# A change to a kernel

A Trainium2 kernel in raw Bass. Each change is traced through the code before it is run; then its result is given, and at the end why.

## The inputs

From the reference program:

~~~python
kernel_name = 'mk_seq_postln_d2_jaxref_r8_d08b66'
~~~

The reference program's inputs, by name, type and shape:

~~~text
L0_attn_x: float32 [2, 1024, 256]
L0_attn_w_qkv: float32 [768, 256]
L0_attn_w_proj: float32 [256, 256]
L0_attn_b_proj: float32 [256]
L0_ffn_router_w: float32 [16, 256]
L0_ffn_expert_bias: float32 [16]
L0_ffn_gate_proj: float32 [16, 256, 224]
L0_ffn_up_proj: float32 [16, 256, 224]
L0_ffn_down_proj: float32 [16, 224, 256]
L1_attn_wq: float32 [256, 3072]
L1_attn_wkv_a: float32 [256, 128]
L1_attn_wkv_b: float32 [64, 4096]
L1_attn_wo: float32 [2048, 256]
L1_attn_kv_norm_scale: float32 [64]
L1_ffn_wq_gate: int32 [704, 256]
L1_ffn_s_gate: float32 [704]
L1_ffn_wq_up: int32 [704, 256]
L1_ffn_s_up: float32 [704]
L1_ffn_wq_down: int32 [256, 704]
L1_ffn_s_down: float32 [256]
~~~

## The kernel

This version passes the check below. Parts that the changes do not touch are left out, as marked.

~~~python
from contextlib import ExitStack
import numpy as np
import concourse.bass as bass
from concourse import mybir
F32 = mybir.dt.float32
F32R = mybir.dt.float32r
BF16 = mybir.dt.bfloat16
I32 = mybir.dt.int32
U32 = mybir.dt.uint32
ALU = mybir.AluOpType
ACT = mybir.ActivationFunctionType
AX_X = mybir.AxisListType.X
P = 128
B, S, C = 2, 1024, 256
# ... lines 15 to 22 left out
E, TOPK, I = 16, 4, 224
# ... lines 24 to 31 left out
QT = S // P
# ... lines 33 to 38 left out
    at, n = {}, 0
    for name, width in (("ident", P), ("cos", QT * ROPE), ("sin", QT * ROPE), ("before", P), ("iota", P), ("headmask", P),
                        ("late_q", P), ("late_k", P), ("late_cols", P), ("row", 1)):
        at[name] = (n, n + width)
# ... lines 43 to 54 left out
    at, _, n = const_columns()
# ... lines 56 to 93 left out
        self.sem, self.engine, self.n = sem, engine, 0
# ... lines 95 to 386 left out
        at = slice(g * self.group, (g + 1) * self.group)
# ... lines 388 to 419 left out
        earlier = m.sb("earlier", [P, NT + 1, E])
# ... lines 421 to 519 left out
                nc.tensor.matmul(rank_ps, cst["before"], flat, start=True, stop=True)
# ... lines 521 to 870 left out
class Latent:
# ... lines 872 to 911 left out
    def project(self, pe, tiles=range(QT)):
        pe.wait_ge(self.loaded, 32)
        for t in tiles:
            for k in range(KC):
                mm = self.nc.tensor.matmul(self.raw_ps[t // self.GT][:, t % self.GT * P:(t % self.GT + 1) * P],
                                           self.x_own[:, k, t * P:(t + 1) * P], self.wkva[:, k, :],
                                           start=k == 0, stop=k == KC - 1)
            if t % self.GT == self.GT - 1:
                mm.then_inc(self.raw_mm, 1)
# ... lines 921 to 985 left out
def phase_collect(nc, bank, cst, power, sums, z, x_tok, xT, x_hl, latent_of, cst_turned, turned_in, turned_loaded):
    with Memory(nc, "collect") as m:
# ... lines 988 to 997 left out
        latent = latent_of(m, 0)
        with nc.Block() as block:
# ... lines 1000 to 1066 left out
            def _(pe):
# ... lines 1068 to 1084 left out
                latent.project(pe, range(GT))
                turn(1)
                pe.wait_ge(xT_sb, OWN * KC)
                latent.project(pe, range(GT, QT))
# ... lines 1089 to 1177 left out
        both = m.sb("both", [P, WIDE])
# ... lines 1179 to 1428 left out
                    c = n * QC + k
                    cols = slice(chunk(k)[1] * WIDE, (chunk(k)[1] + 1) * WIDE)
                    dve.wait_ge(q_mm, c + 1)
                    if n:
                        dve.wait_ge(rot_sb, c - 1)
                    for i, o in ((LORA + 32, LORA), (LORA, LORA + 32)):
                        nc.vector.tensor_tensor(crossed(n, k)[o:o + 32], q_bank(n, k)[i:i + 32], sin[i:i + 32, cols], ALU.mult)
                    if n:
                        dve.wait_ge(q_lo_sb, c - 1)
                    nc.vector.tensor_tensor(rotated(n, k), q_bank(n, k), cos[:, cols], ALU.mult).then_inc(sin_sb, 1)
                def peaks(n, y):
                    t, h, part, _, w, diagonal = pieces[y]
                    half, whole = (peak[:, n % 2, a, t // 2, h, t % 2:t % 2 + 1] for a in range(2))
                    ps = piece_ps[y % 2][:, 0:w]
                    dve.wait_ge(max_mm, n * NP + y + 1)
                    if diagonal:
                        if part:
                            dve.wait_ge(peak_sb, n * NP + y - 1)
                        nc.vector.tensor_tensor_reduce(ps, ps, bf["late_wide"][:, WIDE - w:WIDE], 1.0, half if part else MASKED,
                                                       ALU.add, ALU.max, whole).then_inc(peak_sb, 1)
                    else:
                        nc.vector.tensor_reduce(half, ps, AX_X, ALU.max).then_inc(peak_sb, 1)
                def invert(e, half):
                    cols = slice(half * P, (half + 1) * P)
                    dve.wait_ge(sums_sb, e + 1)
                    if e >= 2 and half == 0:
                        dve.wait_ge(o_sb, e - 1)
                    nc.vector.reciprocal(rden[:, e % 2, cols], den[:, e % 2, cols]).then_inc(rden_sb, 1)
                def beside(item):
                    kind, n, v = item
                    if kind == "query":
                        rope(n, v)
                    else:
                        peaks(n, v)
                dve.wait_ge(turned_loaded, 16)
                dve.wait_ge(clear_sb, 3)
                for item in opening:
                    beside(item)
                for u in range(STEPS):
                    n, x, _, _ = at(u)
                    for item in aside(n, x):
                        beside(item)
                    if x in INVERT_AT:
                        i, half = INVERT_AT[x]
                        if n * NB + i >= 0:
                            invert(n * NB + i, half)
def phase_output(nc, name, bank, cst, power, x_tok, oT, last_den, vo, b, latent_of=None, x_hl=None, quantised=None):
    with Memory(nc, name) as m:
        z = x_tok
        norm = LayerNorm(nc, m, z, x_tok, power, b * QT, QT, 2)
        y_mm, z_sb, x_mm, hi_sb, lo_sb = (m.sem(n) for n in ("y_mm", "z_sb", "x_mm", "hi_sb", "lo_sb"))
        GT = 4
        units = [(g, k) for g in range(NT // GT) for k in range(KC)] if x_hl is not None else []
        early = len(units) // B
        x_ps = [bank[:, 4 + n, :] for n in range(4)]
        latent = latent_of(m, b + 1) if latent_of else None
        y_ps = [bank[:, n, 0:C] for n in range(4)]
        o_hl = m.sb("o_hl", [P, 2, 2, PAIRS, P], F32R)
        o_hi_sb, o_lo_sb = m.sem("o_hi_sb"), m.sem("o_lo_sb")
        rden = m.sb("rden", [P, 2, P])
        rden_sb, divided = m.sem("rden_sb"), m.sem("divided")
        LATE = 2
        PASSES = ((0, 0), (0, 1), (1, 0))
        with nc.Block() as block:
            @block.sync
            def _(sp):
                if latent:
                    latent.load(sp)
                if quantised:
                    quantised.load(sp)
            @block.tensor
            def _(pe):
                def turn(n):
                    g, k = units[n]
                    if n >= 4:
                        pe.wait_ge(lo_sb, n - 3)
                    for i in range(GT):
                        t = g * GT + i
                        if t >= QT:
                            pe.wait_ge(norm.x_sb, t - QT + 1)
# ... lines 1509 to 1520 stand in the diff
                    pe.wait_ge(o_hi_sb, t + 1)
                    for i, (os, vs) in enumerate(PASSES):
                        if os:
                            pe.wait_ge(o_lo_sb, t + 1)
                        for n in range(PAIRS):
                            mm = nc.tensor.matmul(y_ps[t % 4], o_hl[:, t % 2, os, n, :], vo[:, vs, n, :],
                                                  start=i == 0 and n == 0, stop=i == len(PASSES) - 1 and n == PAIRS - 1)
                    mm.then_inc(y_mm, 1)
                for n in range(early, len(units)):
                    turn(n)
            @block.scalar
            def _(act):
                def o_high(t):
                    if t >= 2:
                        act.wait_ge(y_mm, t - 1)
                    if t >= QT - LATE:
                        act.wait_ge(divided, t - QT + LATE + 1)
                    nc.scalar.copy(o_hl[:, t % 2, 0], oT[:, :, t * P:(t + 1) * P]).then_inc(o_hi_sb, 1)
                def high(n):
                    g, k = units[n]
                    act.wait_ge(x_mm, n + 1)
                    nc.scalar.copy(x_hl[:, 0, k, g * WIDE:(g + 1) * WIDE], x_ps[n % 4]).then_inc(hi_sb, 1)
                for t in range(2):
                    o_high(t)
                for n in range(early):
                    high(n)
                if latent:
# ... lines 1548 to 1554 stand in the diff
            @block.gpsimd
            def _(pool):
                def o_low(t):
                    pool.wait_ge(o_hi_sb, t + 1)
                    nc.gpsimd.tensor_tensor(o_hl[:, t % 2, 1], oT[:, :, t * P:(t + 1) * P], o_hl[:, t % 2, 0].bitcast(F32),
                                            ALU.subtract).then_inc(o_lo_sb, 1)
                if latent:
                    latent.make_ones(pool)
                for t in range(2):
                    o_low(t)
                if latent:
                    latent.rms(pool)
                for t in range(2, QT):
                    o_low(t)
                    if t % 2:
                        norm.deviations(pool, (t - 3) // 2)
                norm.deviations(pool, norm.groups - 1)
            @block.vector
            def _(dve):
                def low(n):
                    g, k = units[n]
                    dve.wait_ge(hi_sb, n + 1)
                    at = slice(g * WIDE, (g + 1) * WIDE)
                    nc.vector.tensor_tensor(x_hl[:, 1, k, at], x_ps[n % 4], x_hl[:, 0, k, at].bitcast(F32),
                                            ALU.subtract).then_inc(lo_sb, 1)
                for n in range(LATE):
                    own = oT[:, PAIRS - 1, S - (LATE - n) * P:S - (LATE - n - 1) * P]
                    nc.vector.reciprocal(rden[:, n % 2, :], last_den[:, n * P:(n + 1) * P]).then_inc(rden_sb, 1)
                    dve.wait_ge(rden_sb, n + 1)
                    nc.vector.tensor_tensor(own, own, rden[:, n % 2, :], ALU.mult).then_inc(divided, 1)
                if latent:
                    latent.begin(dve)
                    for g in range(latent.G):
                        latent.copy_raw(dve, g)
                    latent.finish_rows(dve)
# ... lines 1590 to 1596 stand in the diff
                    if latent and t in (5, 6):
                        latent.input_rest(dve, t - 5)
                    dve.wait_ge(y_mm, t + 1)
                    nc.vector.tensor_tensor(z[:, b * QT + t, :], y_ps[t % 4], x_tok[:, b * QT + t, :],
                                            ALU.add).then_inc(z_sb, 1)
                    if quantised and t == 3:
                        quantised.shift(nc, dve)
                    if t % 2:
                        dve.wait_ge(z_sb, t + 1)
                        norm.statistics(dve, t // 2)
                        if t >= 2:
                            norm.normalise(dve, t // 2 - 1)
                norm.normalise(dve, QT // 2 - 1)
                for n in range(early, len(units)):
                    low(n)
class QuantisedWeights:
    def __init__(self, m, xT, gateT_in, upT_in, downT_in, s_gate_in, s_up_in, s_down_in):
        self.scale_ins = s_gate_in, s_up_in, s_down_in
        self.ins = gateT_in, upT_in, downT_in
        self.gate_up = xT.rearrange("p k t -> p (k t)")[:, 0:2 * KC * HID].rearrange("p (a k n) -> p a k n", a=2, k=KC
                                                                                     ).bitcast(I32)
        self.down = m.sb("raw_down", [P, len(HT), C], I32)
        self.w = m.sb("w", [P, 2, KC, HID], F32R)
        self.w_down = m.sb("w_down", [P, len(HT), C], F32R)
        self.s_gate = m.sb("s_gate", [P, len(HT)])
        self.s_up = m.sb("s_up", [P, len(HT)])
        self.s_down = m.sb("s_down", [P, C])
        self.loaded, self.w_sb, self.scales = m.sem("raw_loaded"), m.sem("w_sb"), m.sem("scales")
    def shift(self, nc, dve):
        dve.wait_ge(self.loaded, 16 * 6)
        whole = HID // P
        rest = HT[whole][1]
        for dst, src in ((self.w[:, 0], self.gate_up[:, 0]), (self.w[:, 1], self.gate_up[:, 1]),
                         (self.w_down[:, 0:whole, :], self.down[:, 0:whole, :]),
                         (self.w_down[0:rest, whole, :], self.down[0:rest, whole, :])):
            nc.vector.tensor_scalar(dst, src, -ZERO_POINT, None, ALU.add).then_inc(self.w_sb, 1)
    def load(self, sp):
        gateT_in, upT_in, downT_in = self.ins
        whole = HID // P * P
        for a, src in enumerate((gateT_in, upT_in)):
            for k in range(KC):
                sp.dma_start(self.gate_up[:, a, k, :], src[k * P:(k + 1) * P, :]).then_inc(self.loaded, 16)
        sp.dma_start(self.down[:, 0:HID // P, :], downT_in[0:whole, :].rearrange("(n p) c -> p n c", p=P)
                     ).then_inc(self.loaded, 16)
        sp.dma_start(self.down[0:HID - whole, HID // P, :], downT_in[whole:HID, :]).then_inc(self.loaded, 16)
        s_gate_in, s_up_in, s_down_in = self.scale_ins
        for vec, dst in ((s_gate_in, self.s_gate), (s_up_in, self.s_up)):
            for n, (h0, hw) in enumerate(HT):
                sp.dma_start(dst[0:hw, n:n + 1], vec[h0:h0 + hw].unsqueeze(1)).then_inc(self.scales, 16)
        sp.dma_start(self.s_down[:], s_down_in.partition_broadcast(P)).then_inc(self.scales, 16)
def phase_feed_forward(nc, bank, x_hl, x_tok, power, quantised, out):
    NHT = len(HT)
    with Memory(nc, "ffn") as m:
        w, down = quantised.w, quantised.w_down
        s_gate, s_up, s_down, scales = quantised.s_gate, quantised.s_up, quantised.s_down, quantised.scales
        gate = m.sb("gated", [P, 2, WIDE])
        hid = m.sb("hid", [P, 2, WIDE])
        hid_hl = m.sb("hid_hl", [P, 2, 2, NHT, WIDE], F32R)
        scaled = m.sb("scaled", [P, 2, C])
        z = x_tok
        norm = LayerNorm(nc, m, z, x_tok, power, 0, NT, 2)
        stored = m.sem("stored")
        pad_sb = m.sem("pad_sb")
        gu_mm, gate_sb, hid_sb, hi_sb, lo_sb, y_mm, scaled_sb, z_sb = (
            m.sem(n) for n in ("gu_mm", "gate_sb", "hid_sb", "hi_sb", "lo_sb", "y_mm", "scaled_sb", "z_sb"))
        CT = WIDE // P
        FIRST_DOWN = 2
        norm_at = {ch * NHT + FIRST_DOWN + 2 * (i + 1): (ch - 1) * CT // 2 + i for ch in range(1, NCH) for i in range(CT // 2)}
        with nc.Block() as block:
            @block.sync
            def _(sp):
                for g in range(norm.groups):
                    sp.wait_ge(norm.x_sb, 2 * (g + 1))
                    at = slice(2 * g, 2 * (g + 1))
                    sp.dma_start(out.rearrange("(t p) c -> p t c", p=P)[:, at, :], x_tok[:, at, :]).then_inc(stored, 16)
                sp.wait_ge(stored, 16 * norm.groups)
            @block.tensor
            def _(pe):
                def gate_up(ch, n):
                    h0, hw = HT[n]
                    x = ch * NHT + n
                    if x >= 2:
                        pe.wait_ge(hid_sb, x - 1)
                    for a in range(2):
                        for i in range(2 * KC):
                            part, k = divmod(i, KC)
                            mm = nc.tensor.matmul(bank[0:hw, 2 * (x % 2) + a, :], w[:, a, k, h0:h0 + hw],
                                                  x_hl[:, part, k, ch * WIDE:(ch + 1) * WIDE],
                                                  start=i == 0, stop=i == 2 * KC - 1)
# ... lines 1686 to 1691 stand in the diff
                        for n, (h0, hw) in enumerate(HT):
                            if t % CT == 0:
                                pe.wait_ge(lo_sb if part else hi_sb, ch * NHT + n + 1)
                            mm = nc.tensor.matmul(bank[:, 4 + t % 4, 0:C], hid_hl[:, part, ch % 2, n, i * P:(i + 1) * P],
                                                  down[:, n, :], start=part == 0 and n == 0,
# ... lines 1697 to 1703 stand in the diff
                        if ch and 0 <= n - FIRST_DOWN < CT:
                            down_of((ch - 1) * CT + n - FIRST_DOWN)
                for t in range(NT - CT, NT):
                    down_of(t)
            @block.scalar
            def _(act):
                def high(x):
                    n, ch = x % NHT, x // NHT
                    hw = HT[n][1]
                    act.wait_ge(hid_sb, x + 1)
                    if n == 0 and ch >= 2:
                        act.wait_ge(y_mm, (ch - 1) * CT)
                    nc.scalar.copy(hid_hl[0:hw, 0, ch % 2, n, :], hid[0:hw, x % 2, :]).then_inc(hi_sb, 1)
                act.wait_ge(scales, 16 * (2 * NHT + 1))
                for x in range(NCH * NHT):
                    n = x % NHT
                    hw = HT[n][1]
                    act.wait_ge(gu_mm, x + 1)
                    if x >= 2:
                        act.wait_ge(hid_sb, x - 1)
                    nc.scalar.activation(gate[0:hw, x % 2, :], bank[0:hw, 2 * (x % 2), :], ACT.Silu,
                                         scale=s_gate[0:hw, n:n + 1]).then_inc(gate_sb, 1)
                    if x:
                        high(x - 1)
                high(NCH * NHT - 1)
            @block.gpsimd
            def _(pool):
# ... lines 1731 to 1736 stand in the diff
                    if x in norm_at:
                        norm.deviations(pool, norm_at[x])
                    pool.wait_ge(hi_sb, x + 1)
                    nc.gpsimd.tensor_tensor(hid_hl[0:hw, 1, ch % 2, n, :], hid[0:hw, x % 2, :],
                                            hid_hl[0:hw, 0, ch % 2, n, :].bitcast(F32), ALU.subtract).then_inc(lo_sb, 1)
                for g in range((NT - CT) // 2 - 1, NT // 2):
                    norm.deviations(pool, g)
            @block.vector
            def _(dve):
                def sum_of(t):
                    dve.wait_ge(y_mm, t + 1)
                    nc.vector.tensor_tensor(scaled[:, t % 2, :], bank[:, 4 + t % 4, 0:C], s_down[:],
                                            ALU.mult).then_inc(scaled_sb, 1)
                    dve.wait_ge(scaled_sb, t + 1)
                    nc.vector.tensor_tensor(z[:, t, :], scaled[:, t % 2, :], x_tok[:, t, :], ALU.add).then_inc(z_sb, 1)
                    if t % 2:
                        if t >= 2:
                            norm.normalise(dve, t // 2 - 1)
                        dve.wait_ge(z_sb, t + 1)
                        norm.statistics(dve, t // 2)
                dve.wait_ge(scales, 16 * (2 * NHT + 1))
                for ch in range(NCH):
                    for n, (h0, hw) in enumerate(HT):
                        x = ch * NHT + n
                        dve.wait_ge(gate_sb, x + 1)
                        if x >= 2:
                            dve.wait_ge(lo_sb, x - 1)
                        nc.vector.scalar_tensor_tensor(hid[0:hw, x % 2, :], bank[0:hw, 2 * (x % 2) + 1, :],
                                                       s_up[0:hw, n:n + 1], gate[0:hw, x % 2, :], ALU.mult,
                                                       ALU.mult).then_inc(hid_sb, 1)
                        if ch and 0 <= n - FIRST_DOWN < CT:
                            sum_of((ch - 1) * CT + n - FIRST_DOWN)
                for t in range(NT - CT, NT):
                    sum_of(t)
                norm.normalise(dve, NT // 2 - 1)
def program(nc, x, xT_in, wqkvT, wprojT, bproj, routerT, rbias, gate, up, down, wqT, wq, wkva, wkvbT, wo, kvscale,
            gateT, s_gate, upT, s_up, downT, s_down, table, turned_in, out):
    x_rows = nc.dram_tensor("x_rows", (T, C), F32).ap()
    wqk_rows = nc.dram_tensor("wqk_rows", (PAIRS, P, KC, 2 * P), F32).ap()
    sums = [nc.dram_tensor(f"sums{s}", (FAR + P, C), F32).ap() for s in range(2)]
    with Memory(nc, "all") as m:
        bank = m.ps("bank", [P, 8, WIDE])
        at, kept, width = const_columns()
        cst_kept = m.sb("cst", [P, kept])
        cst = {n: cst_kept[:, a:z] for n, (a, z) in at.items() if z <= kept}
        bft = m.sb("bf", [P, 8, P], BF16)
        bf = {n: bft[:, i, :] for i, n in enumerate(("ident", "less", "late_k"))}
        bf["late_cols"] = bft[:, 3:4, :].rearrange("p a m -> p (a m)")
        bf["late_wide"] = bft[:, 4:8, :].rearrange("p a m -> p (a m)")
        power = m.sb("power", [P, NT])
        x_tok = m.sb("x_tok", [P, NT, C])
        xT = m.sb("xT", [P, KC, T])
        vo = m.sb("vo", [P, 2, PAIRS, C], F32R)
        wqk_stored = m.sem("wqk_stored")
        with Memory(nc, "early") as me:
            z = me.sb("z", [P, NT, C])
            weights_loaded = me.sem("weights_loaded")
            zero = me.sb("zero", [P, C])
            router_w = me.sb("router_w", [P, KC, E])
            router_b = me.sb("router_b", [P, E])
            router_loaded, zeroed, rows_stored = (me.sem(n) for n in ("router_loaded", "zeroed", "rows_stored"))
            cst_early = me.sb("cst", [P, width - kept])
            cst_tile = (cst_kept, slice(0, kept)), (cst_early, slice(kept, width))
            cst.update({n: cst_early[:, a - kept:z - kept] for n, (a, z) in at.items() if a >= kept})
            w_gu = me.sb("w_gu", [P, E * KC * 2 * I])
            logit_ps = bank[:, 5, 0:NT * E].rearrange("p (t e) -> p t e", e=E)
            phase_linear_attention(nc, bank, cst_tile, table, cst, bf, x_tok, xT, z, x, xT_in, wqkvT, wprojT, bproj,
                                   w_gu, weights_loaded, logit_ps, gate, up, zero, sums, power, x_rows, router_w, router_b,
                                   router_loaded, routerT, rbias, zeroed, rows_stored)
            slot_row = me.sb("slot_row", [P, SLOT_TILES], I32)
            slot_far = me.sb("slot_far", [P, SLOT_TILES], I32)
            slot_w = me.sb("slot_w", [P, SLOT_TILES])
            tile_expert = me.sb("tile_expert", [1, SLOT_TILES], I32)
            w_down = me.sb("w_down", [IH, E * 2 * C])
            phase_route(nc, bank, cst, xT, logit_ps, router_b, router_loaded, slot_row, slot_far, slot_w, tile_expert,
                        z[:].rearrange("p (k t) c -> p k (t c)", k=KC), x_tok, wqk_rows, vo, wqk_stored, wqT, wq, wkvbT, wo,
                        w_down, weights_loaded, down)
            phase_experts(nc, bank, cst, w_gu, w_down, weights_loaded, 16 * (2 * E + 1), zeroed, rows_stored, x_rows,
                          sums, slot_row, slot_far, slot_w, tile_expert)
        with Memory(nc, "late") as ml:
# ... lines 1817 to 1865 left out
~~~

## The check

Each version is built for the chip and then run in the instruction-level simulator with its race detector on. The run must end, and the outputs must be finite and agree with the reference within bounds. A version can fail by a data race, a semaphore race, a deadlock, NaN or inf, wrong values, a read of memory that it has not written, or a refusal by the build. The simulator fills memory that was never written with NaN and refuses most reads of bytes that still belong to an earlier tile.

## Change 1, to the kernel above

~~~diff
--- before.py
+++ after.py
@@ -1509,12 +1509,12 @@
                         mm = nc.tensor.transpose(x_ps[n % 4][:, i * P:(i + 1) * P], x_tok[:, t, k * P:(k + 1) * P],
                                                  cst["ident"])
                     mm.then_inc(x_mm, 1)
-                if latent:
-                    latent.project(pe)
                 for n in range(early):
                     turn(n)
                 for t in range(QT):
-                    if latent and t == 3:
+                    if latent and t == 1:
+                        latent.project(pe)
+                    if latent and t == 4:
                         latent.turn(pe)
                     if t >= 4:
                         pe.wait_ge(z_sb, t - 3)
@@ -1548,7 +1548,7 @@
                     latent.highs(act)
                 for t in range(2, QT):
                     o_high(t)
-                    if latent and t == 3:
+                    if latent and t == 4:
                         latent.key_highs(act)
                 for n in range(early, len(units)):
                     high(n)
@@ -1590,7 +1590,7 @@
                 for n in range(early):
                     low(n)
                 for t in range(QT):
-                    if latent and t == 4:
+                    if latent and t == 5:
                         latent.key_rest(dve)
                     if latent and t == 2:
                         latent.weights(dve)
@@ -1686,6 +1686,8 @@
                     mm.then_inc(gu_mm, 1)
                 def down_of(t):
                     ch, i = divmod(t, CT)
+                    if t == 0:
+                        pe.wait_ge(pad_sb, 2)
                     if t >= 4:
                         pe.wait_ge(z_sb, t - 3)
                     for part in range(2):
@@ -1697,7 +1699,6 @@
                                                   stop=part == 1 and n == NHT - 1)
                     mm.then_inc(y_mm, 1)
                 pe.wait_ge(quantised.w_sb, 4)
-                pe.wait_ge(pad_sb, 2)
                 for ch in range(NCH):
                     for n in range(NHT):
                         gate_up(ch, n)
@@ -1731,6 +1732,7 @@
                 last = HT[NHT - 1][1]
                 nc.gpsimd.memset(hid_hl[last:P, :, :, NHT - 1, :].bitcast(F32), 0.0).then_inc(pad_sb, 1)
                 nc.gpsimd.memset(down[last:P, NHT - 1, :].bitcast(F32), 0.0).then_inc(pad_sb, 1)
+                pool.wait_ge(pad_sb, 2)
                 for x in range(NCH * NHT):
                     n, ch = x % NHT, x // NHT
                     hw = HT[n][1]
~~~

### Trace

**Step 1, hunks in order.**
- `phase_output` PE: `latent.project(pe)` moves from before the early turns to the top of t==1. `latent.turn(pe)` moves from t==3 to t==4. `project` touches `raw_ps`, `raw_mm` and `loaded`.
- ACT: `latent.key_highs(act)` moves from after `o_high(3)` to after `o_high(4)`.
- DVE: `latent.key_rest(dve)` moves from t==4 to t==5.
- FFN PE: `pe.wait_ge(pad_sb, 2)` leaves the head of the block and enters `down_of`, only for t==0.
- FFN Pool: `pool.wait_ge(pad_sb, 2)` is added after the two memsets.

**Step 2, project at t==1: can a wait cycle form?** DVE runs `latent.copy_raw` for all groups before its first z sum, so it depends on `raw_mm`. PE must therefore reach t==1 without DVE's z sums.
- y(0) has `if t >= 4: pe.wait_ge(z_sb, ...)`, which is inactive. It needs `o_hi_sb` 1 and `o_lo_sb` 1.
- ACT issues `o_high(0)` and `o_high(1)` before the `if latent:` part. Neither waits on `y_mm` or `divided`, since t<2.
- Pool runs `make_ones`, then `o_low(0)` and `o_low(1)`, and only then `latent.rms(pool)`. The body of `make_ones` is left out.

So y(0) finishes, project runs, and `raw_mm` rises. DVE's `copy_raw` and Pool's `rms` can then go on. For t=2, `o_high(2)` wants `y_mm` 1, which y(0) gives before project, and `o_low(2)` comes after `rms`, which lies behind project, already issued. No cycle shows.

**Step 3, project's banks.** Could project now write a bank that y or x_ps uses?
- x_ps covers banks 4..7 and is used only when `units` is non-empty. Its turn waits `norm.x_sb` at `t - QT + 1` for t>=8, which fits the phase that normalises the second batch (b=1). There `latent_of(m, b + 1)` would ask for batch 2 of B=2. Latent and x_hl therefore appear to exclude each other, though the call itself is left out. With no units, the swap of project and the early turns is empty.
- `raw_ps` itself is left out. In the old order, y(0), y(1) and y(2) followed project on PE with no printed wait on `copy_raw`. A shared bank would already have collided with DVE's reads. Now y(0) precedes project and DVE's z(0) read of bank 0 comes after `copy_raw` on its queue. Nothing printed makes `raw_ps` overlap banks 0..3.

**Step 4, turn, key_highs and key_rest one trip later.** Does the shift break a dependency?
- PE: y(3) needs `o_hi_sb` 4 and `o_lo_sb` 4, then `turn`, then y(4) with `z_sb` 1 and `o_hi_sb` 5.
- ACT: `o_high(4)` waits `y_mm` 3, then `key_highs` follows. `o_high(4)` is ahead of it, so y(4) is not held by `key_highs`.
- DVE: z(4) waits `y_mm` 5, then t==5 starts with `key_rest`. Should `key_highs` wait for part of `key_rest`, DVE gets there: y(4) needs only `o_high(4)` and `o_low(4)`.
- Pool: `o_low(5)` waits `o_hi_sb` 6, which follows `key_highs`, with no demand from `key_rest`. `deviations(0)` after `o_low(3)` needs statistics of z(0) and z(1), which precede t==5 on DVE.

All three moved by one together, so their relative order is the old one. `key_rest` still precedes `input_rest(dve, 0)` within t==5. The last trips t=6,7 are unchanged. The inner waits of these methods are left out.

**Step 5, pad wait in the FFN.** Which PE reads need the padding? `gate_up` reads `w` and `x_hl`, neither padded by these memsets. Only `down_of` reads `hid_hl[:, ...]` and `down[:, n, :]` over all 128 partitions. Its first call is ch=1, n=2, giving t=0, where the new wait stands before any matmul. Later t follow on PE's queue after that passed wait.

**Step 6, did the old wait order other writers?** ACT's `high` writes `[0:hw]`. For n=NHT-1 that is partitions below `last`, and the memset covers `last:P`, so they are disjoint. For other n the columns differ. Pool's `tensor_tensor` has the same shape. The Trainium skill's GPSIMD page warns that consecutive Pool instructions are not a barrier between the cores; the new `pool.wait_ge(pad_sb, 2)` supplies the order. It also reaches onward: `lo_sb` 1 follows it, DVE waits `lo_sb` x-1 from x=2, and ACT waits `hid_sb`. Two increments against a wait of 2 are unambiguous. `shift` wrote `w_down` rows `0:rest`, away from `last:P`.

**Step 7, weighing.** No fault follows from the printed lines. The riskiest access is the `down_of` read of the padding, closed by `if t == 0: pe.wait_ge(pad_sb, 2)`. The residual risk sits in unseen `Latent` bodies and banks. The forecast is a pass.

Verdict before the run: it passes the check (chance of passing: 86 in 100).

### Result

The version passed the check.

## Why change 1 passed

A near version failed with a data race:

~~~text
RaceCondition: Serialization hazard (Pool instruction with Q7 core 0 writing SBUF partitions 64-79 then Pool instruction with Q7 core 4 writing SBUF partitions 64-79): the earlier instruction is Pool instruction #665 and engine Pool is only synchronized with Pool instructions through #663 when the current instruction issues; two Q7 cores both reading, or both writing, the same 16 SBUF partitions at the same time can corrupt data and hang the Pool engine (seen on trn2 hardware). Make the Pool engine wait for the earlier instruction's completion before it issues the current one.
Earlier instruction:
[cut]
~~~

From that version to this one:

~~~diff
--- before.py
+++ after.py
@@ -1733,4 +1733,5 @@
                 nc.gpsimd.memset(hid_hl[last:P, :, :, NHT - 1, :].bitcast(F32), 0.0).then_inc(pad_sb, 1)
                 nc.gpsimd.memset(down[last:P, NHT - 1, :].bitcast(F32), 0.0).then_inc(pad_sb, 1)
+                pool.wait_ge(pad_sb, 2)
                 for x in range(NCH * NHT):
                     n, ch = x % NHT, x // NHT
~~~

The weak place is Pool's move from the memsets to its first `tensor_tensor`. In the parent, `pe.wait_ge(pad_sb, 2)` stood before every `gate_up`, so `gu_mm`, `gate_sb`, `hid_sb` and `hi_sb` all followed both memsets, and Pool's `pool.wait_ge(hi_sb, x + 1)` inherited that order. Moving the PE wait into `down_of` at t==0 cuts this chain: `hi_sb` 1 can arrive with the memsets unfinished.

The near version lacks only `pool.wait_ge(pad_sb, 2)`. Its message has core 0, then core 4, writing partitions 64-79. Cores count from the operand's start, so core 0 there means a start at 64, which fits a memset over `last:P` with `last` 64 (`HT` is not printed). Core 4 there means a start at 0, which fits the `tensor_tensor` on `[0:hw]`. Likely the pair is the second memset, #665, and the x=0 `tensor_tensor`; the cut message does not name them.

The deciding rule comes from the message: two Q7 cores must not both write the same 16 partitions at once, even at different columns. The added wait holds Pool until both increments have arrived. The PE's reads of the padding stay behind `if t == 0: pe.wait_ge(pad_sb, 2)`.

The trace in hindsight. The forecast was right. Step 6 decided it, by naming the new Pool wait and the lack of a barrier between cores. Its reason was incomplete: it tested overlap of bytes ("they are disjoint", "the columns differ"), while the hazard is two cores on one 16-partition group whatever the columns. It also did not trace how the old PE wait had reached Pool through `gu_mm` and `hi_sb`. One sentence of step 4 is false: y(4) does not need "only `o_high(4)` and `o_low(4)`", since `latent.turn(pe)` and the wait for `z_sb` 1 also stand before it on PE's queue, as that step's first bullet says. The wait for `z_sb` 1 is harmless, because z(0) precedes `key_rest` on DVE; the inner waits of `turn` are left out.

Steps 2, 3 and 4 rested partly on left-out `Latent` bodies, `raw_ps` and the call that passes `latent_of`. The simulator pass settles, for the simulator, their doubts about a wait cycle and bank overlap. On a chip: not run.

To carry over. When a wait is moved later on one engine, follow the increments that used to come after it to the other engines. For Pool writes with different start partitions that reach the same 16 partitions, check that a wait for the earlier instruction's completion or an explicit drain separates them even when their columns differ.
